# A change to a kernel

A Trainium2 kernel in raw Bass. Each change is traced through the code before it is run; then its result is given, and at the end why.

## The inputs

The reference program's inputs, by name, type and shape:

~~~text
x: int32 [8, 512]
L0_tok_W: float32 [8000, 192]
L0_attn_time_decay: float32 [192]
L0_attn_time_first: float32 [192]
L0_attn_time_mix_k: float32 [1, 1, 192]
L0_attn_time_mix_v: float32 [1, 1, 192]
L0_attn_time_mix_r: float32 [1, 1, 192]
L0_attn_Wk: float32 [192, 192]
L0_attn_Wv: float32 [192, 192]
L0_attn_Wr: float32 [192, 192]
L0_attn_Wo: float32 [192, 192]
L0_ffn_w_router: float32 [4, 192]
L0_ffn_gamma1: float32 [192]
L0_ffn_beta1: float32 [192]
L0_ffn_w1: float32 [1344, 192]
L0_ffn_b1: float32 [1344]
L0_ffn_w2: float32 [384, 960]
L0_ffn_b2: float32 [384]
L1_attn_ln1_w: float32 [192]
L1_attn_ln1_b: float32 [192]
L1_attn_ln2_w: float32 [192]
L1_attn_ln2_b: float32 [192]
L1_attn_in_proj_w: float32 [902, 192]
L1_attn_conv_w: float32 [512, 4]
L1_attn_conv_b: float32 [512]
L1_attn_dt_bias: float32 [6]
L1_attn_A_log: float32 [6]
L1_attn_D_skip: float32 [6]
L1_attn_ssm_norm_w: float32 [384]
L1_attn_out_proj_w: float32 [192, 384]
L1_attn_fc1_w: float32 [768, 192]
L1_attn_fc2_w: float32 [192, 384]
L1_ffn_Wr: float32 [192, 8]
L1_ffn_w1: float32 [8, 192, 768]
L1_ffn_w3: float32 [8, 192, 768]
L1_ffn_w2: float32 [8, 768, 192]
L1_ffn_s1: float32 [192, 768]
L1_ffn_s3: float32 [192, 768]
L1_ffn_s2: float32 [768, 192]
~~~

## The kernel

This version passes the check below. Parts that the changes do not touch are left out, as marked.

~~~python
from contextlib import ExitStack, contextmanager
import concourse.bass as bass
from concourse import mybir
ALU = mybir.AluOpType
ACT = mybir.ActivationFunctionType
F32 = mybir.dt.float32
BF16 = mybir.dt.bfloat16
I32 = mybir.dt.int32
AX_X = mybir.AxisListType.X
P = 128
C = 192
CH = C // 2
B, T = 8, 512
N = B * T
NB = N // P
J = T // P
# ... lines 17 to 56 left out
def setup_constants(kit):
    nc = kit.nc
    sb = tile_maker(nc, kit.ctx)
    kit.h = sb("h", [P, NB, C])
    kit.ident = sb("ident", [P, P])
    kit.ident16 = sb("ident16", [P, P], BF16)
    kit.minus_half = sb("minus_half", [P, 8])
    kit.passed = kit.pool_dma_sem("passed")
    made = kit.sem("const_made")
    with nc.Block() as block:
        @block.gpsimd
        def _(pool):
            pool.memset(kit.ident[:, :], 0.0).then_inc(made, 1)
            pool.memset(kit.ident16[:, :], 0.0).then_inc(made, 1)
            pool.memset(kit.minus_half[:, :], -0.5).then_inc(made, 1)
            pool.wait_ge(made, 3)
            for m in (kit.ident, kit.ident16):
                pool.affine_select(out=m[:, :], in_=m[:, :], compare_op=ALU.not_equal, fill=1.0, base=0,
                                   pattern=[[-1, P]], channel_multiplier=1).then_inc(made, 1)
            pool.wait_ge(made, 5)
def ln_stats(dve, src, stats, mv, var_eps, eps):
# ... lines 78 to 80 left out
    for j in range(J):
        dve.bn_aggr(mv[:, j, :], stats[:, j, :])
    dve.drain()
    return dve.tensor_scalar(var_eps[:, :], mv[:, :, 1], float(eps), None, ALU.add)
def ln_rstd(kit, pool, rstd, var_eps):
    return pool.tensor_tensor(rstd[:, :], var_eps[:, :], kit.minus_half[:, 0:J], ALU.pow)
def ln_apply(dve, out, src, mv, rstd):
    for j in range(J):
        last = dve.tensor_scalar(out[:, j, :], src[:, j, :], mv[:, j, 0:1], rstd[:, j:j + 1],
                                 ALU.subtract, ALU.mult)
    return last
# ... lines 92 to 96 left out
class MoeInputs:
    def __init__(self, sb):
# ... lines 99 to 106 left out
        self.mv = sb("c_mv", [P, J, 2])
# ... lines 108 to 124 left out
def embed_and_route(kit, a, x1, bands, dealt, moe, work, spare):
    nc = kit.nc
    R = B * EXPERTS0
    with kit.phase() as ctx:
        sb, ps = tile_maker(nc, ctx), psum_maker(nc, ctx)
        tokens = sb("tokens", [P, NB], I32)
        tok_f = sb("tok_f", [P, NB])
        in_vocab = sb("in_vocab", [P, NB])
        tok_tmp = sb("tok_tmp", [P, NB])
        row_of = sb("row_of", [P, NB], I32)
        stats = sb("stats", [P, 2, J, 6])
        mv = sb("mv", [P, 2, J, 2])
# ... lines 137 to 152 left out
        first = sb("first", [P, 3])
        mix = sb("mix", [P, 2, 3, 3])
        wm = sb("wm", [P, 3, 3, 2, C])
        wo = sb("wo", [P, 3, C])
        w_router = sb("w_router", [P, 2, EXPERTS0])
        x1T = sb("b_xT", [P, 2, 2, T])
        probs = sb("probs", [P, NB, EXPERTS0])
        peak = sb("peak", [P, NB])
        mass = sb("mass", [P, NB])
        bits = sb("bits", [P, 1], I32)
        cand = sb("b_cand", [P, 3], I32)
        next3 = sb("b_next3", [P, 3], I32)
        three = sb("b_three", [P, QUARTS, 3], I32)
        add = sb("b_add", [P, 1], I32)
        above = sb("b_above", [P, 1])
        reach = sb("b_reach", [P, 3])
        count3 = sb("b_count3", [P, 3])
        count = sb("count", [P, 1])
        room = sb("room", [P, 1])
        ps_w = ps("a_ps_w", [P, BANKS_A, T])
# ... lines 173 to 179 stand in the diff
        taken = qden[:, 1, 0:2 * P].rearrange("p (w t) -> p w t", w=2)
        ones, same, before = (away[:, 0, i * P:(i + 1) * P] for i in range(3))
        repeat = away[0:R, 1, 0:P]
        ps_s = ps_w[:, 0, 0:P]
        ps_b = ps_w[:, 1, 0:2 * J * R].rearrange("p (w j r) -> p w j r", w=2, j=J)
        ps_k = ps_w[:, 2, 0:8]
        ps_same = ps_w[:, 3, 0:P]
        (small_in, w_loaded, rows_ready, folded, zeroed, cleared, var_ready, rstd_ready, xn_ready, w_psum, w_read,
         met, gaps_ready, exps_ready, z_ready, out_psum, h_done, x1_ready, den_ready, logit_psum, logit_read) = kit.sems(
            "a_small_in a_w_loaded a_rows_ready a_folded a_zeroed a_cleared a_var_ready a_rstd_ready a_xn_ready a_w_psum "
            "a_w_read a_met a_gaps_ready a_exps_ready a_z_ready a_out_psum a_h_done a_x1_ready a_den_ready a_logit_psum "
            "a_logit_read")
        three_set, repeat_set, same_psum, same_ready, before_ready, counted, total_ready, ranked, offset_ready = kit.sems(
            "b_three_set b_repeat_set b_same_psum b_same_ready b_before_ready b_counted b_total_ready b_ranked b_offset_ready")
        shifted, exp_ready, probs_ready, score_psum, taken_ready, taken_psum = kit.sems(
            "b_shifted b_exp_ready b_probs_ready b_score_psum b_taken_ready b_taken_psum")
        moe_in, y_var, y_rstd, y_norm, y_scaled = kit.sems("a_moe_in a_y_var a_y_rstd a_y_norm a_y_scaled")
        rows_in = [kit.pool_dma_sem(f"a_rows_in{n}") for n in range(PAIRSEQ)]
        order = front_order()
        place = {key: n for n, key in enumerate(order)}
        block = ctx.enter_context(nc.Block())
        @block.sync
        def _(sp):
# ... lines 203 to 211 left out
            for e in range(E8):
                sp.dma_start(dealt[e * CAP:(e + 1) * CAP, :].rearrange("(p r) c -> p (r c)", p=P), zeros)\
# ... lines 214 to 222 left out
        def _(pool):
            def gather(p):
                for b in range(2 * J * p, 2 * J * (p + 1)):
                    pool.indirect_dma_start(
                        out=kit.h[:, b, :], out_offset=None, in_=a["emb"],
                        in_offset=bass.IndirectOffsetOnAxis(ap=row_of[:, b:b + 1], axis=0)
# ... lines 229 to 269 left out
        def _(dve):
            normed = [0]
            def norm_pair(p, into):
# ... lines 273 to 275 left out
                for u in range(2):
                    s = 2 * p + u
                    ln_stats(dve, kit.h[:, s * J:(s + 1) * J, :], stats[:, u], mv[:, u], var_eps[:, u], 1e-5)\
                        .then_inc(var_ready, 1)
                for u in range(2):
                    s = 2 * p + u
                    dve.wait_ge(rstd_ready, n + u + 1)
                    last = ln_apply(dve, into(u), kit.h[:, s * J:(s + 1) * J, :], mv[:, u], rstd[:, u])
# ... lines 284 to 289 left out
            def norm_sums(p):
                if p == 2:
                    dve.wait_ge(cleared, 16 * E8)
                norm_pair(p, lambda u: x1[:, (2 * p + u) * J:(2 * p + u + 1) * J, :]).then_inc(x1_ready, 1)
# ... lines 294 to 342 left out
            def add_rows(p):
                for u in range(2):
                    s = 2 * p + u
                    blocks = slice(s * J, (s + 1) * J)
                    dve.wait_ge(out_psum, s + 1)
                    dve.tensor_tensor(kit.h[:, blocks, :], kit.h[:, blocks, :], ps_rows[:, u * J:(u + 1) * J, 0:C],
# ... lines 349 to 356 left out
            dve.tensor_scalar(in_vocab[:, :], tok_f[:, :], float(VOCAB), None, ALU.is_lt)
            dve.tensor_scalar(tok_f[:, :], tok_f[:, :], 0.0, float(VOCAB), ALU.max, ALU.min)
            dve.drain()
            dve.tensor_tensor(in_vocab[:, :], in_vocab[:, :], tok_tmp[:, :], ALU.mult)
            dve.tensor_scalar(tok_f[:, :], tok_f[:, :], -float(VOCAB), None, ALU.add)
# ... lines 362 to 364 left out
            dve.tensor_scalar(row_of[:, :], tok_f[:, :], float(VOCAB), None, ALU.add).then_inc(rows_ready, 1)
            dve.memset(zeros, 0.0).then_inc(zeroed, 1)
# ... lines 367 to 383 left out
            for p in range(PAIRSEQ):
# ... lines 385 to 394 left out
                else:
                    ln_stats(dve, x1[:, 0:J, :], moe.stats, moe.mv, moe.var_eps, 1e-6).then_inc(y_var, 1)
                    dve.wait_ge(y_rstd, 1)
                    ln_apply(dve, moe.y[:, :, 0:C], x1[:, 0:J, :], moe.mv, moe.rstd).then_inc(y_norm, 1)
# ... lines 399 to 402 left out
            dve.tensor_copy(repeat.rearrange("p (j r) -> p j r", j=J),
                            kit.ident[0:R, 0:R].unsqueeze(1).broadcast_to([R, J, R])).then_inc(repeat_set, 1)
# ... lines 405 to 433 left out
            def two_bits(q):
                dve.wait_ge(total_ready, q + 1)
                dve.tensor_scalar(reach[:, :], ps_k[:, 4:7], float(CAP0), 0.0, ALU.is_ge, ALU.add, accum_out=above[:, :])
                dve.drain()
                dve.tensor_scalar(add[:, :], above[:, :], float(1 << (TOP_BIT - 1 - 2 * q)), None, ALU.mult)
# ... lines 439 to 452 left out
            dve.tensor_scalar(room[:, :], ps_k[:, 0:1], -1.0, float(CAP0), ALU.mult, ALU.add)
# ... lines 454 to 472 left out
        def _(pe):
# ... lines 474 to 478 left out
            def turned(p):
                pe.wait_ge(xn_ready, p + 1)
                for i in range(3):
                    dst = bank(("x", p, i))
                    for j in range(J):
                        last = pe.transpose(dst[:, j * P:(j + 1) * P], xn[:, j, i * P:(i + 1) * P], kit.ident[:, :])
# ... lines 485 to 534 left out
            def routed(p):
                pe.wait_ge(x1_ready, p + 1)
                for u in range(2):
                    for c in range(2):
                        n, rows = (P, slice(0, P)) if c == 0 else (C - P, slice(P, C))
                        dst = bank(("t", p, u, c))
                        for j in range(J):
                            last = pe.transpose(dst[0:n, j * P:(j + 1) * P], x1[:, (2 * p + u) * J + j, rows], kit.ident[:, :])
# ... lines 543 to 577 left out
            pe.transpose(ps_s, prob_rows[:, :, :, :].rearrange("p j b e -> p (j b e)"), kit.ident[:, :]).then_inc(score_psum, 1)
# ... lines 579 to 587 left out
            for w in range(2):
                last = pe.transpose(ps_b[:, w, :, :].rearrange("p j r -> p (j r)"), taken[:, w, :], kit.ident[:, :])
            last.then_inc(taken_psum, 1)
        @block.scalar
        def _(act):
# ... lines 593 to 595 left out
            def turned(p):
                if p > 1:
                    act.wait_ge(w_psum, place[("r", p - 2, 2)] + 1)
                for i in range(3):
                    act.activation(xT[:, p % 2, i, 1:T + 1], bank(("x", p, i)), ACT.Copy).then_inc(w_read, 1)
            def keys(p, i):
                if p > 0:
                    act.wait_ge(met, p)
                act.activation(kT[:, i, :], bank(("k", p, i)), ACT.Copy).then_inc(w_read, 1)
            def values(p, i):
                if p > 1:
                    act.wait_ge(z_ready, p - 1)
                act.activation(vT[:, p % 2, i, :], bank(("v", p, i)), ACT.Copy).then_inc(w_read, 1)
# ... lines 609 to 625 left out
            def routed(p):
                for u in range(2):
                    if p > 0:
                        act.wait_ge(logit_psum, 2 * (p - 1) + u + 1)
                    for c in range(2):
                        n = P if c == 0 else C - P
                        act.activation(x1T[0:n, u, c, :], bank(("t", p, u, c))[0:n, :], ACT.Copy).then_inc(w_read, 1)
# ... lines 633 to 671 left out
GS = 4 * J
LEAD = GS + 4
# ... lines 674 to 677 left out
def maxima_of(n):
    return [] if n in NO_MAXIMA else [LEAD + BETWEEN + n - sum(m < n for m in NO_MAXIMA)]
# ... lines 680 to 714 left out
def moe_attention_ffn(kit, a, x1, bands, moe, ssm, spread):
    nc = kit.nc
    with kit.phase() as ctx:
        sb, ps = tile_maker(nc, ctx), psum_maker(nc, ctx)
        gamma, beta, w1, w2_mlp, w2_att, b2 = moe.gamma, moe.beta, moe.w1, moe.w2_mlp, moe.w2_att, moe.b2
        stats, mv, var_eps, rstd, y = moe.stats, moe.mv, moe.var_eps, moe.rstd, moe.y
# ... lines 721 to 807 left out
        def _(pool):
            def finish_y(t):
                blocks = slice(t * J, (t + 1) * J)
# ... lines 811 to 818 left out
                for n, (lo, hi) in enumerate(BANDS):
                    pool.tensor_tensor(y[:, :, lo:hi], y[:, :, lo:hi], bc(bands[:, 0, blocks, n], hi - lo), ALU.mult)
                pool.tensor_copy(y[:, :, C], bands[:, 0, blocks, 0]).then_inc(y_ready, 1)
            def finish_h(t):
                blocks = slice(t * J, (t + 1) * J)
                pool.tensor_tensor(kit.h[:, blocks, :], kit.h[:, blocks, :], x1[:, blocks, :], ALU.add)
                pool.wait_ge(o_read, 2 * t + 2)
                for n, (lo, hi) in enumerate(BANDS):
                    pool.tensor_tensor(o[:, :, lo:hi], o[:, :, lo:hi], bc(bands[:, 1, blocks, n], hi - lo), ALU.mult)
                pool.drain()
                pool.tensor_tensor(kit.h[:, blocks, :], kit.h[:, blocks, :], o[:, :, :], ALU.add).then_inc(h_done, 1)
# ... lines 830 to 837 left out
            pool.tensor_tensor(last, last, x1[:, (B - 1) * J:B * J, :], ALU.add).then_inc(x_added, 1)
# ... lines 839 to 841 left out
        def _(dve):
            def norm_stats(t):
                blocks = slice(t * J, (t + 1) * J)
                dve.drain()
                ln_stats(dve, x1[:, blocks, :], stats, mv, var_eps, 1e-6).then_inc(var_ready, 1)
            def norm_apply(t):
                blocks = slice(t * J, (t + 1) * J)
                dve.wait_ge(rstd_ready, t)
                dve.wait_ge(w_psum, filled["y", t - 1, 1])
                ln_apply(dve, y[:, :, 0:C], x1[:, blocks, :], mv, rstd).then_inc(yn_ready, 1)
# ... lines 852 to 907 left out
            def between(t):
                for n in range(LEAD, LEAD + BETWEEN):
                    if n == LEAD + 2:
# ... lines 911 to 965 left out
            for n in range(LEAD + BETWEEN):
# ... lines 967 to 978 left out
            for k in range(2):
                o_copy(B - 1, k)
                two, blocks = slice(2 * k, 2 * k + 2), slice((B - 1) * J + 2 * k, (B - 1) * J + 2 * k + 2)
                for n, (lo, hi) in enumerate(BANDS):
                    dve.tensor_tensor(o[:, two, lo:hi], o[:, two, lo:hi], bc(bands[:, 1, blocks, n], hi - lo), ALU.mult)
# ... lines 984 to 986 left out
                dve.tensor_tensor(kit.h[:, blocks, :], kit.h[:, blocks, :], o[:, two, :], ALU.add)
        @block.tensor
        def _(pe):
# ... lines 990 to 992 left out
            def y_transpose(t, c):
# ... lines 994 to 996 left out
                for j in range(J):
                    last = pe.transpose(bank(key)[0:CH + c, j * P:(j + 1) * P], y[:, j, c * CH:(c + 1) * CH + c],
                                        kit.ident[:, :])
# ... lines 1000 to 1030 left out
            def max_transpose(t, g):
# ... lines 1032 to 1034 left out
                pe.transpose(bank(key)[0:4 * J, 0:P], neg_max[:, 4 * g:4 * g + 4, :], kit.ident[:, :])\
# ... lines 1036 to 1056 left out
            def att_transpose(t, g):
# ... lines 1058 to 1060 left out
                for j in range(J):
                    last = pe.transpose(bank(key)[:, j * P:(j + 1) * P], att[:, u, j * P:(j + 1) * P], kit.ident[:, :])
                last.then_inc(w_psum, 1)
            def xa_transpose(t, c):
# ... lines 1065 to 1067 left out
                for j in range(J):
                    last = pe.transpose(bank(key)[0:CH, j * P:(j + 1) * P], xa[:, j, c * CH:(c + 1) * CH],
                                        kit.ident[:, :])
# ... lines 1071 to 1088 left out
            def between(t):
                first = iter(range(LEAD, LEAD + BETWEEN))
# ... lines 1091 to 1150 left out
            for n in range(LEAD + BETWEEN):
# ... lines 1152 to 1166 left out
        def _(act):
            def y_copy(t, c):
                key = ("y", t, c)
                act.wait_ge(w_psum, filled[key])
                act.activation(yT[0:CH + c, c, :], bank(key)[0:CH + c, :], ACT.Copy).then_inc(w_by_act, 1)
# ... lines 1172 to 1175 left out
            def xa_copy(t, c):
                key = ("xa", t, c)
                act.wait_ge(w_psum, filled[key])
                act.activation(xaT[:, c, :], bank(key)[0:CH, :], ACT.Copy).then_inc(w_by_act, 1)
            def att_copy(t, g):
# ... lines 1181 to 1184 left out
                act.activation(att[:, (t * G3 + g) % 2, :], ps_a[:, :], ACT.Copy).then_inc(a_read, 1)
# ... lines 1186 to 1230 left out
        last, first = t >= 0, t + 1 < B
# ... lines 1232 to 1254 left out
class SsmInputs:
# ... lines 1256 to 1270 left out
    def norm_sums(self, dve, rows):
        for j in range(J):
            dve.bn_stats(self.stats1[:, j, :], rows[:, j, :])
# ... lines 1274 to 1282 left out
    def norm_rows(self, dve, rows, xm):
        for dst, k in ((self.y, 1), (xm, 0)):
            for j in range(J):
                dve.tensor_scalar(dst[:, j, 0:C], rows[:, j, :], self.mv1[:, j, 0:1], self.rstd1[:, k, j:j + 1],
# ... lines 1287 to 1294 left out
def state_space_block(kit, a, ssm):
    nc = kit.nc
    with kit.phase() as ctx:
# ... lines 1298 to 1354 left out
        (loaded, made, sel_ready, tables, picks, a_exp, w_scaled, w_psum, y_psum, c_moved, v1_ready, r1_ready, y_ready, abs_ready, e_ready, u_ready,
# ... lines 1356 to 1386 left out
        def _(pool):
# ... lines 1388 to 1390 left out
            def make():
                pool.memset(ones[:, :], 1.0).then_inc(made, 1)
                pool.memset(after16[:, :, :], 0.0).then_inc(made, 1)
                pool.wait_ge(made, 2)
                pool.affine_select(out=upto[:, :], in_=ones[:, :], compare_op=ALU.is_ge, fill=0.0, base=0,
                                   pattern=[[1, P]], channel_multiplier=-1).then_inc(made, 1)
                pool.affine_select(out=past[:, :], in_=ones[:, :], compare_op=ALU.is_ge, fill=0.0, base=-1,
                                   pattern=[[-1, P]], channel_multiplier=1).then_inc(made, 1)
                pool.affine_select(out=after16[:, :, :], in_=after16[:, :, :], compare_op=ALU.is_ge, fill=LOWEST_LOG,
                                   base=0, pattern=[[0, 4], [1, P]], channel_multiplier=-1).then_inc(made, 1)
# ... lines 1401 to 1421 left out
        def _(dve):
# ... lines 1423 to 1543 left out
            def apply_2(t):
                dve.wait_ge(r2_ready, t + 1)
                ln_apply(dve, y2[:, :, 0:C], x2, mv2, rstd2)
# ... lines 1547 to 1634 left out
        def _(pe):
# ... lines 1636 to 1642 left out
            def turn_rows(k, t, c):
# ... lines 1644 to 1650 left out
                for j in range(J):
                    last = pe.transpose(bank(key)[:, j * P:(j + 1) * P], src[:, j, c * P:(c + 1) * P], kit.ident[:, :])
# ... lines 1653 to 1659 left out
            def projections(*keys):
                for n, key in enumerate(keys):
# ... lines 1662 to 1671 left out
                    else:
                        w, col, rows = weights(key)
                        pe.matmul(bank(key), w[half, 1, col:col + P], rows[half, 1, :], start=True, stop=False)
                for key in keys:
# ... lines 1676 to 1679 left out
                    else:
                        w, col, rows = weights(key)
                        last = pe.matmul(bank(key), w[:, 0, col:col + P], rows[:, 0, :], start=False, stop=True)
                    last.then_inc(w_psum, 1)
            def running_sums(t):
                key = ("sums", t, 0)
                pe.wait_ge(log_ready, t + 1)
                if t == 0:
                    pe.wait_ge(made, 5)
# ... lines 1689 to 1719 left out
            def turn_x(t, j):
# ... lines 1721 to 1724 left out
                for m in range(KD):
                    last = pe.transpose(bank(key)[:, m * P:(m + 1) * P], conv[:, t % 2, m, j * P:(j + 1) * P],
                                        kit.ident[:, :])
                last.then_inc(w_psum, 1)
            def turn_b(t):
                key = ("bt", t, 0)
                free(key)
                for j in range(J):
                    last = pe.transpose(bank(key)[:, j * DS:(j + 1) * DS], conv[0:DS, t % 2, 3, j * P:(j + 1) * P],
                                        kit.ident[0:DS, 0:DS])
# ... lines 1735 to 1777 left out
            def turn_gated(t, j):
# ... lines 1779 to 1782 left out
                for m in range(KD):
                    last = pe.transpose(bank(key)[:, m * P:(m + 1) * P], yy[:, m, j * P:(j + 1) * P], kit.ident[:, :])
# ... lines 1785 to 1850 left out
        def _(act):
# ... lines 1852 to 1857 left out
            def x_copy(t, i):
# ... lines 1859 to 1864 left out
                act.activation(xin[:, m, TAPS - 1:], bank(key), ACT.Copy)
# ... lines 1866 to 1904 left out
            def cb_copy(t):
# ... lines 1906 to 1909 left out
                act.activation(cb[:, :, :].rearrange("p j n -> p (j n)"), bank(key), ACT.Copy).then_inc(by_act["cb"], 1)
            def b_copy(t):
                key = ("bt", t, 0)
                act.wait_ge(w_psum, place[key] + 1)
                act.activation(b_tm[:, :, :].rearrange("p j n -> p (j n)"), bank(key)[:, 0:J * DS], ACT.Copy)\
# ... lines 1915 to 1954 left out
                    for m in range(KD):
                        gate_silu(t, m)
                if t + 2 < B:
                    affine("y", t + 2, 0)
                    affine("y", t + 2, 1)
            act.activation(neg_a[:, :], neg_a[:, :], ACT.Exp).then_inc(a_exp, 1)
            affine("y", 0, 0)
            affine("y", 0, 1)
            act.wait_ge(sel_ready, 1)
            act.activation(unpick[:, :, :], bc(sel[:, :], P), ACT.Copy, scale=-1.0).then_inc(tables, 1)
            act.activation(pick_half[:, :, :], bc(sel[:, :], HP), ACT.Copy).then_inc(tables, 1)
            for t in range(-1, B):
                turn(t)
E8 = 8
INNER = 4 * C
IT = INNER // P
CAP = 1280
SLOTS = E8 * CAP
NOWHERE = float(1 << 20)
LO = P // E8
# ... lines 1975 to 1981 stand in the diff
TILES = E8 * CHUNKS
IP = IT // 2
FR = IT + 2
def past(eng, sem, n):
    if n > 0:
        eng.wait_ge(sem, n)
def experts_tower(kit, a, dealt, out, out_rows):
    nc = kit.nc
    with kit.phase() as ctx:
        sb, ps = tile_maker(nc, ctx), psum_maker(nc, ctx)
        V = [P, NB, E8]
        x1 = sb("e_x1", [P, NB, CX])
        xT = sb("e_xT", [P, B, 2, T])
        wr = sb("wr", [P, 2, E8])
        s13 = sb("e_s13", [P, 3, INNER])
        s2 = sb("e_s2", [P, IT, C])
        stats = sb("e_stats", [P, 2, J, 6])
        mv = sb("e_mv", [P, 2, J, 2])
        var_eps = sb("e_var_eps", [P, 2, J])
        rstd = sb("e_rstd", [P, 2, J])
        gate = sb("e_gate", [P, 2, T])
        f = sb("e_f", [P, FR, T])
        tag = sb("r_tag", [P, NB], I32)
        weight = sb("weight", [P, 2, NB])
        slot = sb("slot", [P, 2, NB], I32)
# ... lines 2007 to 2010 left out
        peak = sb("r_peak", [P, 2, NB])
        mass = sb("r_mass", [P, NB])
        slot_f = sb("slot_f", [P, 2, NB])
        rows = sb("r_rows", [P, 2, P])
# ... lines 2015 to 2020 left out
        before = sb("before", [P, P])
# ... lines 2022 to 2029 left out
        add = sb("r_add", [P, 1], I32)
# ... lines 2031 to 2038 left out
        xe = sb("m_x", [P, 2, CB, CX])
        xeT = sb("m_xT", [P, 2, 2, CT])
        w_of = sb("m_w_of", [P, 2, CB])
        row_of = sb("m_row_of", [P, 2, CB], I32)
# ... lines 2043 to 2047 left out
        ps_t = ps_ts[:, 0, :].rearrange("p (c n) -> p c n", c=2)
# ... lines 2049 to 2052 left out
        fe = f[:, :, :].rearrange("p m n -> p (m n)")[:, 0:2 * IT * CT].rearrange("p (k m n) -> p k m n", k=2, m=IT)
        gate_e = gate[:, :, :].rearrange("p b (k n) -> p b k n", k=2)
        ps_te = ps_ts[:, 0, :].rearrange("p (c n) -> p c n", c=2)
# ... lines 2056 to 2058 left out
        wr_in, s_in, var_ready, rstd_ready, xn_ready, dup_ready, xT_psum, xT_ready, logit_psum = kit.sems(
            "e_wr_in e_s_in e_var_ready e_rstd_ready e_xn_ready e_dup_ready e_xT_psum e_xT_ready e_logit_psum")
        g_psum, g_ready, u_psum, f_ready, o_psum, h_done, out_set = kit.sems(
            "e_g_psum e_g_ready e_u_psum e_f_ready e_o_psum e_h_done e_out_set")
        made, made_f, same_psum, same_ready, before_ready, shifted, exp_ready = kit.sems(
            "r_made r_made_f r_same_psum r_same_ready r_before_ready r_shifted r_exp_ready")
        score_ready, rows_psum, counted, total_ready, more_counted, more_total, slots_ready, slots_psum = kit.sems(
            "r_score_ready r_rows_psum r_counted r_total_ready r_more_counted r_more_total r_slots_ready r_slots_psum")
        slot_ready, w1_ready = kit.sems("r_slot_ready r_w1_ready")
        scattered = kit.pool_dma_sem("s_scattered")
        w_in = [kit.sem(f"m_w_in{u}") for u in range(2)]
        x_in = [kit.sem(f"m_x_in{k}") for k in range(2)]
        stored = kit.pool_dma_sem("m_stored")
        meta_ready, xeT_psum, xeT_ready, ge_psum, ge_ready, ue_psum, fe_ready, oe_psum, oe_ready, oe_free = kit.sems(
            "m_meta_ready m_xT_psum m_xT_ready m_g_psum m_g_ready m_u_psum m_f_ready m_o_psum m_o_ready m_o_free")
        block = ctx.enter_context(nc.Block())
        @block.sync
        def _(sp):
            def load_expert(e):
                for dst, src in ((w13e, a["w13e"]), (w2e, a["w2e"])):
                    sp.dma_start(dst[:, e % 2], src[e]).then_inc(w_in[e % 2], 16)
            sp.dma_start(wr[:, :, :], a["wr"]).then_inc(wr_in, 16)
            for dst, src in ((s13[:, :, :], a["s13"]), (s2[:, :, :], a["s2"])):
                sp.dma_start(dst, src).then_inc(s_in, 16)
# ... lines 2083 to 2089 stand in the diff
                sp.dma_start(out[:, blocks, :], kit.h[:, blocks, :]).then_inc(out_set, 16)
            for n in range(1, TILES):
# ... lines 2092 to 2099 stand in the diff
        @block.gpsimd
        def _(pool):
            def root(s):
                pool.wait_ge(var_ready, s + 1)
                past(pool, xn_ready, s - 1)
                ln_rstd(kit, pool, rstd[:, s % 2, :], var_eps[:, s % 2, :]).then_inc(rstd_ready, 1)
            root(0)
            pool.memset(hotT[:, :], 0.0).then_inc(made, 1)
            for e in range(E8):
                pool.memset(order[:, e:e + 1], float(E8 - e))
            root(1)
            pool.wait_ge(made, 1)
            pool.affine_select(out=hotT[:, :].rearrange("e (b f) -> e b f", f=E8),
                               in_=hotT[:, :].rearrange("e (b f) -> e b f", f=E8), compare_op=ALU.not_equal,
                               fill=1.0, base=0, pattern=[[0, LO], [-1, E8]], channel_multiplier=1)
            pool.memset(ones[:, :], 1.0)
            pool.iota(first_i[:, :], pattern=[[0, 1]], base=-1, channel_multiplier=CAP).then_inc(made, 1)
            root(2)
            for q in range(QUARTS):
                for n in range(3):
                    last = pool.memset(three[:, q, n:n + 1], (n + 1) << (TOP_BIT - 1 - 2 * q))
                if q == 7:
                    root(3)
            last.then_inc(made, 1)
            root(4)
# ... lines 2125 to 2131 stand in the diff
                               pattern=[[1, P]], channel_multiplier=-1).then_inc(before_ready, 1)
            root(7)
            pool.wait_ge(made, 5)
            pool.wait_ge(dup_ready, B)
            pool.wait_ge(slot_ready, 1)
# ... lines 2137 to 2158 stand in the diff
                if n + 1 < TILES:
                    meta(n + 1)
                if n == 0:
                    pool.wait_ge(out_set, B * 16)
                pool.wait_ge(meta_ready, n + 1)
                pool.wait_ge(oe_ready, n + 1)
                kit.apart(pool)
                for r in range(CB):
                    pool.indirect_dma_start(
                        out=out_rows, out_offset=bass.IndirectOffsetOnAxis(ap=row_of[:, n % 2, r:r + 1], axis=0),
                        in_=o[:, n % 2, r, :], in_offset=None, bounds_check=N - 1, oob_is_err=False,
                        compute_op=ALU.add).then_inc(stored, 16)
                pool.wait_ge(stored, (n + 1) * CB * 16)
                pool.sem_inc(oe_free, 1)
        @block.vector
        def _(dve):
            def norm_stats(s):
                dve.drain()
                ln_stats(dve, kit.h[:, s * J:(s + 1) * J, :], stats[:, s % 2], mv[:, s % 2], var_eps[:, s % 2], 1e-5)\
# ... lines 2178 to 2184 stand in the diff
                dve.wait_ge(g_ready, q + 1)
                dve.wait_ge(u_psum, q + 1)
                if m >= 2:
                    past(dve, o_psum, s)
                dve.tensor_tensor(f[:, q % FR, :], ps_u[:, q % 2, :], gate[:, q % 2, :], ALU.mult).then_inc(f_ready, 1)
            def residual(s):
                dve.wait_ge(o_psum, s + 1)
                blocks = slice(s * J, (s + 1) * J)
                dve.tensor_tensor(kit.h[:, blocks, :], kit.h[:, blocks, :], rows_of(ps_o)[:, :, 0:C], ALU.add)\
                   .then_inc(h_done, 1)
            norm_stats(0)
            norm_stats(1)
            norm_apply(0)
            for s in range(1, B):
                if s + 1 < B:
                    norm_stats(s + 1)
                norm_apply(s)
                hidden(s - 1)
                if s == 2:
                    dve.wait_ge(made, 2)
# ... lines 2205 to 2230 left out
                dve.tensor_reduce(mass[:, :], mark8[:, :, :], AX_X, ALU.max)
                dve.drain()
                dve.tensor_tensor(hot[k][:, :, :], mark8[:, :, :], bc(mass[:, :], E8), ALU.is_equal)
                dve.drain()
            dve.wait_ge(made, 3)
            best(0, probs)
            dve.scalar_tensor_tensor(out=probs2[:, :, :], in0=hot[0][:, :, :], scalar=-4.0, in1=probs[:, :, :],
                                     op0=ALU.mult, op1=ALU.add)
            residual(0)
            dve.drain()
            best(1, probs2)
            hidden(8)
            dve.tensor_tensor(mass[:, :], peak[:, 0, :], peak[:, 1, :], ALU.add)
            dve.drain()
            dve.tensor_scalar(mass[:, :], mass[:, :], 1e-9, None, ALU.max)
            dve.drain()
            dve.reciprocal(mass[:, :], mass[:, :])
            dve.drain()
            dve.tensor_tensor(weight[:, :, :], peak[:, :, :], mass[:, :].unsqueeze(1).broadcast_to([P, 2, NB]), ALU.mult)
            dve.drain()
# ... lines 2251 to 2257 stand in the diff
            dve.drain()
            dve.scalar_tensor_tensor(out=score[:, :, :], in0=rank8[:, :, :], scalar=-1.0, in1=score[:, :, :],
                                     op0=ALU.add, op1=ALU.add).then_inc(score_ready, 1)
            dve.memset(bits[:, :], 0)
            dve.tensor_copy(cand[:, :], three[:, 0, :])
            dve.wait_ge(rows_psum, 1)
            dve.tensor_copy(rows[:, :, :], ps_r)
            dve.drain()
            flat = rows[:, :, :].rearrange("p a b -> p (a b)")
            mark_flat = mark[:, :, :].rearrange("p a b -> p (a b)")
            def count_three(q):
                for n in range(3):
                    last = dve.tensor_scalar(mark3[:, n, :], flat, cand[:, n:n + 1].bitcast(F32), 0.0, ALU.is_ge, ALU.add,
                                             accum_out=count3[:, n:n + 1])
                last.then_inc(counted, 1)
                if q + 1 < QUARTS:
                    dve.tensor_tensor(next3[:, :], three[:, q + 1, :], bits[:, :].broadcast_to([P, 3]), ALU.bitwise_or)
            def two_bits(q):
                dve.wait_ge(total_ready, q + 1)
                dve.tensor_scalar(reach[:, :], ps_k[:, 4:7], float(CAP), 0.0, ALU.is_ge, ALU.add, accum_out=above[:, :])
                dve.drain()
                dve.tensor_scalar(add[:, :], above[:, :], float(1 << (TOP_BIT - 1 - 2 * q)), None, ALU.mult)
# ... lines 2280 to 2305 left out
            dve.tensor_scalar(tie[:, :, :], rows[:, :, :], kth, None, ALU.is_equal)
# ... lines 2307 to 2309 left out
            dve.tensor_scalar(room[:, :], ps_k[:, 1:2], -1.0, float(CAP), ALU.mult, ALU.add)
# ... lines 2311 to 2344 left out
                dve.wait_ge(ue_psum, q + 1)
                dve.tensor_tensor(fe[:, n % 2, 2 * i:2 * i + 2, :], ps_ue[i], gate_e[:, q % 2], ALU.mult)\
                   .then_inc(fe_ready, 1)
            def weighted(n):
                dve.wait_ge(oe_psum, n + 1)
                dve.wait_ge(meta_ready, n + 1)
                past(dve, oe_free, n - 1)
                for r in range(CB):
                    last = dve.tensor_scalar(o[:, n % 2, r, :], ps_oe[:, r, 0:C], w_of[:, n % 2, r:r + 1], None,
                                             ALU.mult)
                last.then_inc(oe_ready, 1)
            for n in range(TILES):
                for i in range(IP):
                    times_gate(n, i)
                if n > 0:
                    weighted(n - 1)
            weighted(TILES - 1)
        @block.tensor
        def _(pe):
            def turned(s, half):
                pe.wait_ge(dup_ready, s + 1)
# ... lines 2366 to 2373 stand in the diff
                for j in range(J):
                    n, here = (s * J + j) * E8, slice(j * P, (j + 1) * P)
                    pe.matmul(ps_l[:, n:n + E8], xT[:, s, 0, here], wr[:, 0, :], start=True, stop=False)
                    last = pe.matmul(ps_l[:, n:n + E8], xT[:, s, 1, here], wr[:, 1, :], start=False, stop=True)
                last.then_inc(logit_psum, 1)
            def main(q):
                s, here = q // IT, slice(q % IT * P, (q % IT + 1) * P)
                past(pe, g_ready, q - 1)
                pe.matmul(ps_g[:, q % 2, :], s13[:, 0, here], xT[:, s, 0, :], start=True, stop=False)
                past(pe, f_ready, q - 1)
                pe.matmul(ps_u[:, q % 2, :], s13[:, 1, here], xT[:, s, 0, :], start=True, stop=False)
            def rest(q):
                s, here = q // IT, slice(q % IT * P, (q % IT + 1) * P)
                pe.matmul(ps_g[:, q % 2, :], s13[0:HALF, 2, here], xT[0:HALF, s, 1, :], start=False, stop=True)\
                  .then_inc(g_psum, 1)
                pe.matmul(ps_u[:, q % 2, :], s13[HALF:P, 2, here], xT[HALF:P, s, 1, :], start=False, stop=True)\
                  .then_inc(u_psum, 1)
            def pair(q):
                main(q)
                rest(q)
# ... lines 2394 to 2451 left out
            for hi in range(2):
                last = pe.transpose(ps_r[:, hi, :], score[:, hi * LO:(hi + 1) * LO, :].rearrange("p b e -> p (b e)"),
                                    kit.ident[:, :])
# ... lines 2455 to 2469 left out
                output(2, j)
                total(11 + j)
            pair(20)
            pe.wait_ge(before_ready, 1)
            offsets(1)
            pair(21)
            offsets(2)
            pair(22)
            pe.wait_ge(slots_ready, 1)
            for hi in range(2):
                last = pe.transpose(ps_r[:, hi, :], rank[:, hi, :], kit.ident[:, :])
            last.then_inc(slots_psum, 1)
            pair(23)
            for q in range(24, B * IT):
                if q % 2 == 0:
                    pair(q)
                else:
                    pair_from_rest(q)
                if q % IT == 1:
                    outputs_free(q // IT - 1)
# ... lines 2490 to 2500 stand in the diff
            def row_halves(n):
                u, b = n // CHUNKS % 2, n % 2
                if n % CHUNKS == 0:
                    pe.wait_ge(w_in[u], (n // CHUNKS // 2 + 1) * 32)
                pe.wait_ge(xeT_ready, n + 1)
                past(pe, ge_ready, n * IP)
                past(pe, fe_ready, n * IP)
                for m in range(IT):
                    i, k = m // 2, m % 2
                    pe.matmul(ps_ge[i][:, k, :], w13e[0:HALF, u, 2, part(m)], xeT[0:HALF, b, 1, :],
                              start=k == 0, stop=False, skip_group_check=True)
                    pe.matmul(ps_ue[i][:, k, :], w13e[HALF:P, u, 2, part(m)], xeT[HALF:P, b, 1, :],
                              start=k == 0, stop=False, skip_group_check=True)
            def whole_rows(n, i):
                u, b = n // CHUNKS % 2, n % 2
                for dst, w, done in ((ps_ge[i], 0, ge_psum), (ps_ue[i], 1, ue_psum)):
                    for k in range(2):
                        last = pe.matmul(dst[:, k, :], w13e[:, u, w, part(2 * i + k)], xeT[:, b, 0, :], start=False,
                                         stop=k == 1, skip_group_check=True)
                    last.then_inc(done, 1)
# ... lines 2521 to 2525 left out
                    for m in range(IT):
                        last = pe.matmul(ps_oe[:, r, 0:C], fe[:, b, m, r * P:(r + 1) * P], w2e[:, u, m, :],
                                         start=m == 0, stop=m == IT - 1)
                last.then_inc(oe_psum, 1)
            turned_rows(0)
            outputs_free(B - 1)
            for j in range(J):
                output(B - 1, j)
            pe.wait_ge(h_done, B)
            for n in range(TILES):
                row_halves(n)
                for i in range(IP):
                    whole_rows(n, i)
                if n + 1 < TILES:
                    turned_rows(n + 1)
                if n > 0:
                    outputs(n - 1)
            outputs(TILES - 1)
        @block.scalar
        def _(act):
# ... lines 2546 to 2552 stand in the diff
            def gated(q):
                act.wait_ge(g_psum, q + 1)
                past(act, f_ready, q - 1)
                act.activation(gate[:, q % 2, :], ps_g[:, q % 2, :], ACT.Silu).then_inc(g_ready, 1)
            widened(0)
            x_copy(0, 0)
            x_copy(0, 1)
            for q in range(7):
                widened(q + 1)
                x_copy(q + 1, 0)
                gated(q)
                x_copy(q + 1, 1)
            gated(7)
            act.wait_ge(shifted, 1)
            act.activation(probs[:, :, :], probs[:, :, :], ACT.Exp).then_inc(exp_ready, 1)
            for q in range(8, B * IT):
                gated(q)
            def rows_copy(n):
                act.wait_ge(xeT_psum, n + 1)
                act.activation(xeT[:, n % 2], ps_te, ACT.Copy).then_inc(xeT_ready, 1)
            def gated_pair(n, i):
                q = n * IP + i
                act.wait_ge(ge_psum, q + 1)
                if q < 2:
                    act.wait_ge(f_ready, B * IT)
                past(act, fe_ready, q - 1)
                act.activation(gate_e[:, q % 2], ps_ge[i], ACT.Silu).then_inc(ge_ready, 1)
            rows_copy(0)
            for n in range(TILES):
                for i in range(IP):
                    gated_pair(n, i)
                if n + 1 < TILES:
                    rows_copy(n + 1)
def store_output(kit, out):
    nc = kit.nc
    stored = kit.sem("stored")
    with nc.Block() as block:
        @block.sync
        def _(sp):
            sp.dma_start(out, kit.h[:, :, :]).then_inc(stored, 16)
            sp.wait_ge(stored, 16)
# ... lines 2594 to 2600 stand in the diff
        setup_constants(kit)
        if PHASES > 1:
            ssm = SsmInputs(tile_maker(nc, ctx))
            with ExitStack() as layer:
                sb = tile_maker(nc, layer)
                x1 = sb("x1", [P, NB, C])
                bands = sb("bands", [P, 2, NB, EXPERTS0])
                moe = MoeInputs(sb)
                embed_and_route(kit, a, x1, bands, dealt, moe, ssm.xm, ssm.w_in)
                moe_attention_ffn(kit, a, x1, bands, moe, ssm, spread)
        if PHASES > 2:
            state_space_block(kit, a, ssm)
        if PHASES > 3:
            experts_tower(kit, a, dealt, out, out_rows)
        else:
            store_output(kit, out)
def lay_out(i):
    import numpy as np
    def rows(w):
        w = np.asarray(w)
        return np.ascontiguousarray(w.reshape(2, CH, w.shape[1]).transpose(1, 0, 2))
# ... lines 2622 to 2631 left out
    w1 = np.zeros((CH + 1, 2, MLP + 3 * C), np.float32)
    w1[0:CH] = rows(np.asarray(i["L0_ffn_w1"]).T)
# ... lines 2634 to 2638 left out
    return {
        "x": np.ascontiguousarray(np.asarray(i["x"]).reshape(NB, P).T),
        "emb": np.concatenate([i["L0_tok_W"], np.zeros((1, C), np.float32)]),
# ... lines 2642 to 2646 left out
        "w_router": np.concatenate([np.asarray(i["L0_ffn_w_router"]).T, np.zeros((2 * P - C, EXPERTS0), np.float32)])
# ... lines 2648 to 2665 left out
        "wr": np.concatenate([i["L1_ffn_Wr"], np.zeros((2 * P - C, E8), np.float32)]).reshape(2, P, E8).transpose(1, 0, 2),
# ... lines 2667 to 2672 left out
def kernel(**inputs):
# ... lines 2674 to 2678 left out
    aps = {n[3:]: nc.dram_tensor(n, v.shape, mybir.dt.from_np(v.dtype), kind="ExternalInput").ap()
           for n, v in arrays.items()}
    out = nc.dram_tensor("out", (N, C), F32, kind="ExternalOutput").ap()
# ... lines 2682 to 2684 left out
~~~

## The check

Each version is built for the chip and then run in the instruction-level simulator with its race detector on. The run must end, and the outputs must be finite and agree with the reference within bounds. A version can fail by a data race, a semaphore race, a deadlock, NaN or inf, wrong values, a read of memory that it has not written, or a refusal by the build. The simulator fills memory that was never written with NaN and refuses most reads of bytes that still belong to an earlier tile.

## Change 1, to the kernel above

~~~diff
--- before.py
+++ after.py
@@ -173,7 +173,7 @@
         ps_o = ps("a_ps_o", [P, 4, T])
         w_raw = vT[:, :, :, :].rearrange("p u i t -> p (u i t)")[:, 0:9 * C].rearrange("p (g o n) -> p g o n", g=3, o=3)
         prob_rows = fresh[:, 0, 0:J * B * EXPERTS0].rearrange("p (j b e) -> p j b e", j=J, b=B)
-        zeros = x1[:, :, :].rearrange("p b c -> p (b c)")[:, NB * C - CAP * CX // P:]
+        zeros = x1[:, :, :].rearrange("p b c -> p (b c)")[:, NB * C - CAP * CD // P:]
         ps_rows = ps_o[:, :, :].rearrange("p a (b n) -> p (a b) n", b=2)
         score, mark, tie, tie_rank = (pnum[:, 0, i * P:(i + 1) * P] for i in range(4))
         mark3 = pnum[:, 1, 0:3 * P].rearrange("p (n t) -> p n t", n=3)
@@ -1975,7 +1975,9 @@
 HALF = P // 2
 CW = C + HALF
 HIDDEN_AT = {0: 10, 1: 11, 2: 12, 3: 13, 7: 14, 8: 15, 9: 16, 10: 17, 11: 18, 12: 19}
-CX = CW + 2
+LEAD = 2
+CD = LEAD + C
+CX = LEAD + CW
 CB = 2
 CT = CB * P
 CHUNKS = CAP // CT
@@ -2083,7 +2085,11 @@
             for e in range(2):
                 load_expert(e)
             sp.wait_ge(scattered, 2 * NB * 16)
-            sp.dma_start(xe[:, 0], dealt[0:CT, :].rearrange("(b p) c -> p b c", p=P)).then_inc(x_in[0], 16)
+            def load_rows(n):
+                rows = dealt[n * CT:(n + 1) * CT, :].rearrange("(b p) c -> p b c", p=P)
+                sp.dma_start(xe[:, n % 2, :, 0:CD], rows).then_inc(x_in[n % 2], 16)
+                sp.dma_start(xe[:, n % 2, :, CD:CX], rows[:, :, LEAD + P:CD]).then_inc(x_in[n % 2], 16)
+            load_rows(0)
             for s in range(B):
                 blocks = slice(s * J, (s + 1) * J)
                 sp.wait_ge(h_done, s + 1)
@@ -2092,8 +2098,7 @@
                 e, k = n // CHUNKS, n % CHUNKS
                 past(sp, xeT_psum, n - 1)
                 past(sp, meta_ready, n - 1)
-                sp.dma_start(xe[:, n % 2], dealt[n * CT:(n + 1) * CT, :].rearrange("(b p) c -> p b c", p=P))\
-                  .then_inc(x_in[n % 2], 16)
+                load_rows(n)
                 if k == 1 and 1 <= e < E8 - 1:
                     sp.wait_ge(oe_psum, e * CHUNKS)
                     load_expert(e + 1)
@@ -2125,7 +2130,7 @@
             pool.iota(tag[:, :], pattern=[[-P, NB]], base=N, channel_multiplier=-1).then_inc(made, 1)
             root(5)
             pool.wait_ge(made, 4)
-            pool.tensor_copy(x1[:, :, CW + 1], tag[:, :]).then_inc(made, 1)
+            pool.tensor_copy(x1[:, :, 1], tag[:, :]).then_inc(made, 1)
             root(6)
             pool.wait_ge(same_ready, 1)
             pool.affine_select(out=before[:, :], in_=same[:, :], compare_op=ALU.is_gt, fill=0.0, base=0,
@@ -2137,22 +2142,22 @@
             kit.apart(pool)
             for k in range(2):
                 if k == 1:
-                    pool.tensor_copy(x1[:, :, CW], weight[:, 1, :]).then_inc(w1_ready, 1)
+                    pool.tensor_copy(x1[:, :, 0], weight[:, 1, :]).then_inc(w1_ready, 1)
                     pool.wait_ge(w1_ready, 1)
                     kit.apart(pool)
                 for b in range(NB):
                     pool.indirect_dma_start(
                         out=dealt, out_offset=bass.IndirectOffsetOnAxis(ap=slot[:, k, b:b + 1], axis=0),
-                        in_=x1[:, b, :], in_offset=None, bounds_check=SLOTS - 1, oob_is_err=False
+                        in_=x1[:, b, 0:CD], in_offset=None, bounds_check=SLOTS - 1, oob_is_err=False
                     ).then_inc(scattered, 16)
-                    if (b + 1) % (NB // 2) == 0:
+                    if (b + 1) % 8 == 0:
                         pool.wait_ge(scattered, (k * NB + b + 1) * 16)
             pool.wait_ge(scattered, 2 * NB * 16)
             def meta(n):
-                pool.wait_ge(x_in[n % 2], (n // 2 + 1) * 16)
+                pool.wait_ge(x_in[n % 2], (n // 2 + 1) * 32)
                 past(pool, oe_ready, n - 1)
-                pool.tensor_copy(w_of[:, n % 2, :], xe[:, n % 2, :, CW])
-                pool.tensor_scalar(row_of[:, n % 2, :], xe[:, n % 2, :, CW + 1], -1.0, float(N), ALU.mult, ALU.add)\
+                pool.tensor_copy(w_of[:, n % 2, :], xe[:, n % 2, :, 0])
+                pool.tensor_scalar(row_of[:, n % 2, :], xe[:, n % 2, :, 1], -1.0, float(N), ALU.mult, ALU.add)\
                     .then_inc(meta_ready, 1)
             meta(0)
             for n in range(TILES):
@@ -2178,7 +2183,7 @@
                     .then_inc(var_ready, 1)
             def norm_apply(s):
                 dve.wait_ge(rstd_ready, s + 1)
-                ln_apply(dve, x1[:, s * J:(s + 1) * J, 0:C], kit.h[:, s * J:(s + 1) * J, :], mv[:, s % 2],
+                ln_apply(dve, x1[:, s * J:(s + 1) * J, LEAD:CD], kit.h[:, s * J:(s + 1) * J, :], mv[:, s % 2],
                          rstd[:, s % 2]).then_inc(xn_ready, 1)
             def hidden(q):
                 s, m = q // IT, q % IT
@@ -2251,7 +2256,7 @@
             dve.tensor_tensor(score[:, :, :], hot[0][:, :, :], bc(weight[:, 0, :], E8), ALU.mult)
             dve.tensor_tensor(mark8[:, :, :], hot[1][:, :, :], bc(weight[:, 1, :], E8), ALU.mult)
             dve.tensor_tensor(rank8[:, :, :], hot[0][:, :, :], hot[1][:, :, :], ALU.add)
-            dve.tensor_copy(x1[:, :, CW], weight[:, 0, :])
+            dve.tensor_copy(x1[:, :, 0], weight[:, 0, :])
             hidden(9)
             dve.drain()
             dve.tensor_tensor(score[:, :, :], score[:, :, :], mark8[:, :, :], ALU.add)
@@ -2366,8 +2371,8 @@
                 past(pe, xT_ready, 2 * s + half)
                 for r in range(2):
                     b = s * J + half * 2 + r
-                    pe.transpose(ps_t[:, 0, r * P:(r + 1) * P], x1[:, b, 0:P], kit.ident[:, :])
-                    last = pe.transpose(ps_t[:, 1, r * P:(r + 1) * P], x1[:, b, P:CW], kit.ident[:, :])
+                    pe.transpose(ps_t[:, 0, r * P:(r + 1) * P], x1[:, b, LEAD:LEAD + P], kit.ident[:, :])
+                    last = pe.transpose(ps_t[:, 1, r * P:(r + 1) * P], x1[:, b, LEAD + P:CX], kit.ident[:, :])
                 last.then_inc(xT_psum, 1)
             def router(s):
                 pe.wait_ge(xT_ready, 2 * s + 2)
@@ -2490,11 +2495,11 @@
                     for j in range(J):
                         output(q // IT - 1, j)
             def turned_rows(n):
-                pe.wait_ge(x_in[n % 2], (n // 2 + 1) * 16)
+                pe.wait_ge(x_in[n % 2], (n // 2 + 1) * 32)
                 past(pe, xeT_ready, n)
                 for r in range(CB):
-                    pe.transpose(ps_te[:, 0, r * P:(r + 1) * P], xe[:, n % 2, r, 0:P], kit.ident[:, :])
-                    last = pe.transpose(ps_te[:, 1, r * P:(r + 1) * P], xe[:, n % 2, r, P:CW], kit.ident[:, :])
+                    pe.transpose(ps_te[:, 0, r * P:(r + 1) * P], xe[:, n % 2, r, LEAD:LEAD + P], kit.ident[:, :])
+                    last = pe.transpose(ps_te[:, 1, r * P:(r + 1) * P], xe[:, n % 2, r, LEAD + P:CX], kit.ident[:, :])
                 last.then_inc(xeT_psum, 1)
             def part(m):
                 return slice(m * P, (m + 1) * P)
@@ -2546,7 +2551,7 @@
             def widened(s):
                 blocks = slice(s * J, (s + 1) * J)
                 act.wait_ge(xn_ready, s + 1)
-                act.activation(x1[:, blocks, C:CW], x1[:, blocks, P:C], ACT.Copy).then_inc(dup_ready, 1)
+                act.activation(x1[:, blocks, CD:CX], x1[:, blocks, LEAD + P:CD], ACT.Copy).then_inc(dup_ready, 1)
             def x_copy(s, half):
                 act.wait_ge(xT_psum, 2 * s + half + 1)
                 act.activation(xT[:, s, :, half * 2 * P:(half + 1) * 2 * P], ps_t, ACT.Copy).then_inc(xT_ready, 1)
@@ -2594,7 +2599,7 @@
 PHASES = 4
 def lm_tower(nc, a, out_rows):
     out = out_rows.rearrange("(b p) c -> p b c", p=P)
-    dealt = nc.dram_tensor("dealt", (SLOTS, CX), F32, kind="Internal").ap()
+    dealt = nc.dram_tensor("dealt", (SLOTS, CD), F32, kind="Internal").ap()
     spread = nc.dram_tensor("spread", (G3, P, 3, T), BF16, kind="Internal").ap()
     with ExitStack() as ctx:
         kit = Kit(nc, ctx)
~~~

### Trace

1. The hunks, in order.
- `zeros`: the tail slice of the embed phase's `x1` shrinks from CAP*CX/P to CAP*CD/P columns.
- Constants: module-level `LEAD = 2`, `CD = LEAD + C`, `CX = LEAD + CW`.
- `load_rows(n)`: two loads into `xe[:, n % 2]`, each adding 16 to `x_in[n % 2]`. It is used for tile 0 and for the tiles in the loop.
- Pool: the tag goes to column 1 of `x1` and the weight to column 0. The scatter reads `x1[:, b, 0:CD]` and waits every 8 blocks. `meta` waits for multiples of 32 and reads columns 0 and 1 of `xe`.
- DVE: `norm_apply` writes `LEAD:CD`; the first weight goes to column 0.
- PE: `turned` and `turned_rows` read from `LEAD`; the latter waits for multiples of 32.
- Act: `widened` copies `LEAD + P:CD` to `CD:CX`.
- `dealt` becomes (SLOTS, CD).

2. Widths. C=192, HALF=64, CW=256. The old CX is 258; the new CD is 194 and CX is 2+256=258. `x1` and `xe` keep their sizes, so there is no growth in space. `LEAD:LEAD+P` is 2:130, 128 wide. `LEAD+P:CX` is 130:258, 128 wide. The duplicate goes from 130:194 (64) into 194:258 (64). All shapes agree.

3. Does the zeroing of `dealt` still match? CAP*CD/P = 1280*194/128 = 1940, an integer. NB*C=6144, so `zeros` starts at 4204. The destination of expert e is 1280 rows viewed as `(p r) c` with r=10, giving 10*194=1940 per partition. Element 4204 falls in block 21 (4032 to 4223), which belongs to s=5 and so to pair p=2. `if p == 2: dve.wait_ge(cleared, 16 * E8)` precedes the writes of blocks 16 to 23. Pairs 0 and 1 write blocks 0 to 15 only. The overwrite stays ordered after the DMAs that read the zeros.

4. Is `x_in` sound with two DMAs on one semaphore? The Trainium skill's page "DMA: Bandwidth & Descriptors" says that only the full count means all data landed, and that two DMAs in flight can fill each other's partial counts. Here both belong to one tile and the wait asks for both: tile 0 waits for 32, tile 2 for 64. Tile 2's loads follow `past(sp, xeT_psum, 1)` and `past(sp, meta_ready, 1)`. Both of those need `x_in[0]` at 32 first, so increments from tiles 0 and 2 do not mix. The two destinations 0:194 and 194:258 are disjoint. The second load reads `dealt` rather than the first load's result, and `sp.wait_ge(scattered, 2 * NB * 16)` precedes it.

5. The scatter. `in_=x1[:, b, 0:CD]` is 194 contiguous elements, equal to a row of `dealt`. Column 0 is written by DVE for k=0 and rewritten by pool for k=1. Waits come at b=7, 15, 23 and 31; the last for k=0 is 32*16, after which `pool.tensor_copy(x1[:, :, 0], weight[:, 1, :])` runs. It cannot overwrite data that is still being scattered. The `w1_ready` wait then orders the next DMAs. The tag in column 1 is followed by `made` 5, which pool waits for.

6. Do columns 0 and 1 collide with other accesses? `norm_apply` writes 2:194, `widened` writes 194:258, and the transposes read 2:258. No reader of `x1` in the first transposes touches 0 or 1. In `meta`, column 0 is the weight and column 1 the tag, as scattered; both are fp32 SBUF operands on GpSimd, as before. The data layout of the last phase closes.

7. Are the new names free? `CD` has no other printed definition. `LEAD` has one: in the same module, above, stands `GS = 4 * J` and `LEAD = GS + 4`. With J=4 that is GS=16 and LEAD=20. The hunk at line 1975 rebinds the same global to 2. Does anything read it afterwards?

8. `def maxima_of(n): return [] if n in NO_MAXIMA else [LEAD + BETWEEN + n - sum(...)]` reads it when called. `moe_attention_ffn` reads it in `for n in range(LEAD + BETWEEN)` on DVE and on PE, in `for n in range(LEAD, LEAD + BETWEEN)` with `if n == LEAD + 2` on DVE, and in `first = iter(range(LEAD, LEAD + BETWEEN))` on PE. These bodies run from `lm_tower`, called by `kernel`, after the whole module has been executed. Python resolves a global at the call, so they all see 2. Anything computed at module level in lines 674 to 677 was computed with 20.

9. What does that do to the attention's schedule? The opening loop makes maxima 0 to 19+BETWEEN before the change and 0 to 1+BETWEEN after it. `between(t)` made 20 to 19+BETWEEN and now makes 2 to 1+BETWEEN. A step n of the main part made number 20+BETWEEN+n minus the skipped steps and now makes 2+BETWEEN+n minus them. If the main part's step count is unchanged, the highest index reached drops by 18. For later sequences, indices below LEAD must come from an unprinted part; that part either still covers 0 to 19 or now covers only 0 and 1.

10. What meets this first? `max_transpose(t, g)` turns `neg_max[:, 4 * g:4 * g + 4, :]`, which needs the maxima of group g. Its wait is in left-out lines 1032 to 1034, and so are the waits of the bodies for single maxima. In this kernel's style, such waits are fixed counts for (t, g) on semaphores, as in `filled[key]`. With 18 steps missing from the opening loop, PE likely waits for a count that is never supplied, and DVE in turn waits for banks that PE should fill. That is a stop on every schedule.

11. Alternatives. A table such as `filled`, if built from the same shortened order, could lack a key and end in a Python error during the build. If PE did not wait by count, `neg_max` would be read stale or unwritten, giving a data race or NaN. The deciding lines are left out. The main part's fixed group structure with count waits makes the stop more likely than either.

12. Weighing. The expert phase's relayout holds in each place traced. The fault is the rebinding of `LEAD` from 20 to 2, which shortens the lead of `moe_attention_ffn`, a phase that runs before the changed one. It is met on every schedule and precedes anything in `experts_tower`. The forecast is a deadlock in the attention phase, with a build error over a missing key as the second possibility.

Verdict before the run: it deadlocks (chance of passing: 3 in 100).

### Result

The version deadlocked.

~~~text
DeadlockException: Deadlock detected!
simulate(): machine quiescent with 25 timeline(s) still parked — deadlock:
  core 0 I-1982: parked on SemWait { wait: SyncWait { sync_type: semaphore, id: 162, ant_name: Some("c_mxT_ready"), wait_mode: sem_ge_imm, wait_value: Some(1), wait_reg: None }, receive_overhead_ns: 0 }
  core 0 I-2407: parked on SemWait { wait: SyncWait { sync_type: semaphore, id: 151, ant_name: Some("c_var_ready"), wait_mode: sem_ge_imm, wait_value: Some(2), wait_reg: None }, receive_overhead_ns: 35 }
  core 0 I-2613: parked on SemWait { wait: SyncWait { sync_type: semaphore, id: 159, ant_name: Some("c_m_psum"), wait_mode: sem_ge_imm, wait_value: Some(11), wait_reg: None }, receive_overhead_ns: 7 }
  core 0 I-4229: parked on SemWait { wait: SyncWait { sync_type: semaphore, id: 170, ant_name: Some("c_max_placed0"), wait_mode: sem_ge_imm, wait_value: Some(16), wait_reg: None }, receive_overhead_ns: 29 }
[cut]
~~~

## Trying a fix

Steps 7 and 8 found it: `LEAD` rebound from 20 to 2 shortens the attention phase's opening loop. The cut message shows that phase parked on `c_mxT_ready` 1, `c_m_psum` 11, `c_var_ready` 2 and `c_max_placed0` 16. The row layout needs a name of its own wherever it uses `LEAD`.

~~~diff
--- before.py
+++ after.py
@@ -1976,7 +1976,7 @@
 CW = C + HALF
 HIDDEN_AT = {0: 10, 1: 11, 2: 12, 3: 13, 7: 14, 8: 15, 9: 16, 10: 17, 11: 18, 12: 19}
-LEAD = 2
-CD = LEAD + C
-CX = LEAD + CW
+ROW_LEAD = 2
+CD = ROW_LEAD + C
+CX = ROW_LEAD + CW
 CB = 2
 CT = CB * P
@@ -2089,5 +2089,5 @@
                 rows = dealt[n * CT:(n + 1) * CT, :].rearrange("(b p) c -> p b c", p=P)
                 sp.dma_start(xe[:, n % 2, :, 0:CD], rows).then_inc(x_in[n % 2], 16)
-                sp.dma_start(xe[:, n % 2, :, CD:CX], rows[:, :, LEAD + P:CD]).then_inc(x_in[n % 2], 16)
+                sp.dma_start(xe[:, n % 2, :, CD:CX], rows[:, :, ROW_LEAD + P:CD]).then_inc(x_in[n % 2], 16)
             load_rows(0)
             for s in range(B):
@@ -2184,5 +2184,5 @@
             def norm_apply(s):
                 dve.wait_ge(rstd_ready, s + 1)
-                ln_apply(dve, x1[:, s * J:(s + 1) * J, LEAD:CD], kit.h[:, s * J:(s + 1) * J, :], mv[:, s % 2],
+                ln_apply(dve, x1[:, s * J:(s + 1) * J, ROW_LEAD:CD], kit.h[:, s * J:(s + 1) * J, :], mv[:, s % 2],
                          rstd[:, s % 2]).then_inc(xn_ready, 1)
             def hidden(q):
@@ -2372,6 +2372,6 @@
                 for r in range(2):
                     b = s * J + half * 2 + r
-                    pe.transpose(ps_t[:, 0, r * P:(r + 1) * P], x1[:, b, LEAD:LEAD + P], kit.ident[:, :])
-                    last = pe.transpose(ps_t[:, 1, r * P:(r + 1) * P], x1[:, b, LEAD + P:CX], kit.ident[:, :])
+                    pe.transpose(ps_t[:, 0, r * P:(r + 1) * P], x1[:, b, ROW_LEAD:ROW_LEAD + P], kit.ident[:, :])
+                    last = pe.transpose(ps_t[:, 1, r * P:(r + 1) * P], x1[:, b, ROW_LEAD + P:CX], kit.ident[:, :])
                 last.then_inc(xT_psum, 1)
             def router(s):
@@ -2499,6 +2499,6 @@
                 past(pe, xeT_ready, n)
                 for r in range(CB):
-                    pe.transpose(ps_te[:, 0, r * P:(r + 1) * P], xe[:, n % 2, r, LEAD:LEAD + P], kit.ident[:, :])
-                    last = pe.transpose(ps_te[:, 1, r * P:(r + 1) * P], xe[:, n % 2, r, LEAD + P:CX], kit.ident[:, :])
+                    pe.transpose(ps_te[:, 0, r * P:(r + 1) * P], xe[:, n % 2, r, ROW_LEAD:ROW_LEAD + P], kit.ident[:, :])
+                    last = pe.transpose(ps_te[:, 1, r * P:(r + 1) * P], xe[:, n % 2, r, ROW_LEAD + P:CX], kit.ident[:, :])
                 last.then_inc(xeT_psum, 1)
             def part(m):
@@ -2552,5 +2552,5 @@
                 blocks = slice(s * J, (s + 1) * J)
                 act.wait_ge(xn_ready, s + 1)
-                act.activation(x1[:, blocks, CD:CX], x1[:, blocks, LEAD + P:CD], ACT.Copy).then_inc(dup_ready, 1)
+                act.activation(x1[:, blocks, CD:CX], x1[:, blocks, ROW_LEAD + P:CD], ACT.Copy).then_inc(dup_ready, 1)
             def x_copy(s, half):
                 act.wait_ge(xT_psum, 2 * s + half + 1)
~~~

The attention phase reads `LEAD` as 20 again, so its maxima and the counts on them return to the passing schedule. The expert phase keeps its offset of 2, its widths of 194 and 258 and its waits for 32. The patch adds no space and no semaphore. What remains open is the relayout itself, which the deadlock kept from running; a left-out reader of the old columns could still fail. The printed code gives no sign of one, so a pass is likely. Chance of passing: 88 in 100.

The patched version passed the check.

The pass confirms that the second binding of `LEAD` was the fault and that the expert relayout passes the check with it gone; the patched version was not run on a chip. The patch cures the fault: every printed use in the expert phase takes a name of its own, and `LEAD` stays 20 for the attention. It gives up no part of the change and adds no wait. The relayout's hunks were tested only together.

## Why change 1 failed

The rule is Python's: a function looks a module-level name up when it runs, so the last binding made while the module loads serves every function that runs after the load, whichever phase it stands in. Before the change `LEAD = GS + 4` was the only printed binding, and that kept the attention phase's order of work in step with its waits. The code lines of the waits that close the circle are left out.

A chip would be harmed too: the Trainium skill's page "Debugging Trainium Hangs" lists unsatisfiable semaphore waits as a cause of hangs (not run).

The trace in hindsight. The forecast was right. Step 7 decided it, by finding the second binding of `LEAD`; step 8 listed its readers, and the result and the repair bear both out. Step 10 rested partly on left-out lines: that PE waits for a count that is never supplied, and that DVE in turn waits for banks that PE should fill. The message names attention semaphores but not the engines parked on them. The result settles step 11's doubt: the build gave a program, so no missing key stopped it, and the run stopped before its outputs could be compared. The relayout traced in steps 2 to 6 is kept by the patched version, which passed.

To carry over. When a change adds a module-level constant, search the whole module for any other binding of that name and for functions that read it at call time, including phases the change does not edit.
